# A change to a kernel

A Trainium2 kernel in raw Bass. Each change is traced through the code before it is run; then its result is given, and at the end why.

## The inputs

From the reference program:

~~~python
kernel_name = 'mk_adaln_d1_jaxref_r8_3aa023'
~~~

The reference program's inputs, by name, type and shape:

~~~text
L0_attn_x: float32 [4, 1024, 256]
L0_attn_Wk: float32 [256, 256]
L0_attn_bk: float32 [256]
L0_attn_Wv: float32 [256, 256]
L0_attn_bv: float32 [256]
L0_attn_Wr: float32 [256, 256]
L0_attn_br: float32 [256]
L0_attn_Wo: float32 [256, 256]
L0_attn_bo: float32 [256]
L0_attn_tmk: float32 [1, 1, 256]
L0_attn_tmv: float32 [1, 1, 256]
L0_attn_tmr: float32 [1, 1, 256]
L0_attn_time_decay: float32 [256]
L0_attn_time_first: float32 [256]
L0_ffn_gate_w: float32 [8, 256]
L0_ffn_Wg: float32 [8, 256, 64]
L0_ffn_Wu: float32 [8, 256, 64]
L0_ffn_Wd: float32 [8, 64, 256]
L0_ffn_sWg: float32 [256, 128]
L0_ffn_sWu: float32 [256, 128]
L0_ffn_sWd: float32 [128, 256]
L0_c: float32 [4, 256]
L0_wmod: float32 [256, 1536]
~~~

## The kernel

This version passes the check below. Parts that the changes do not touch are left out, as marked.

~~~python
from collections import namedtuple
from contextlib import ExitStack
import concourse.bass as bass
from concourse import mybir
ALU = mybir.AluOpType
ACT = mybir.ActivationFunctionType
AX = mybir.AxisListType
F32 = mybir.dt.float32
F32R = mybir.dt.float32r
P = 128
B, T, H = 4, 1024, 256
KH = H // P
CH = 512
TT = CH // P
NC = B * T // CH
E, M = 8, 64
NP = E * M // P
NB = NP + 1
EPS = 1e-5
START = -1e30
K, V, R, O = range(4)
NROWS = 26
EXP_SET = "natural_log_exp_and_others"
SILU_SET = "silu_and_others"
Chunk = namedtuple("Chunk", "n batch half")
def chunk(n):
    return Chunk(n, n // 2, n % 2) if 0 <= n < NC else None
def of_chunk(emit):
# ... lines 29 to 32 left out
def adaln_rwkv_moe(nc, x, Wk, bk, Wv, bv, Wr, br, Wo, bo, tmk, tmv, tmr, time_decay, time_first,
# ... lines 34 to 36 left out
    with ExitStack() as ctx:
        def sb(name, shape, dt=F32):
            return ctx.enter_context(nc.sbuf_tensor(name, shape, dt))
        def sem(name):
            return ctx.enter_context(nc.semaphore(name))
        ident = sb("ident", [P, P])
        sel = sb("sel", [2 * E, NP, P], F32R)
        prio = sb("prio", [P, TT, E])
        small = sb("small", [P, 3, TT])
        rows = sb("rows", [NROWS, P])
        cols = sb("cols", [P, NROWS])
        condT = sb("condT", [P, 2 * B])
        decay = sb("decay", [P, KH])
        fall = sb("fall", [P, KH])
        minus_tf = sb("minus_tf", [P, KH])
        half_br = sb("half_br", [P, KH])
        modc = sb("modc", [P, 4, KH, B])
# ... lines 54 to 57 left out
        WT = sb("WT", [P, 4, KH, H])
# ... lines 59 to 61 left out
        rest = sb("rest", [P, 3 * KH])
        w_up_h = sb("w_up_h", [P, KH, 2, NB * P], F32R)
        w_up_l = sb("w_up_l", [P, KH, 2, NB * P], F32R)
# ... lines 65 to 85 left out
        pool_n = sb("pool_n", [P, 2 * KH * CH])
        pool_g = sb("pool_g", [P, NB * CH])
        act = sb("act", [P, NB, CH])
        wmod_sb = pool_x[:, :].rearrange("p (k q) -> p k q", k=KH)
        x1 = [pool_x[:, h * TT * H:(h + 1) * TT * H].rearrange("p (t h) -> p t h", t=TT) for h in range(2)]
        x1.append(x1_third[:, :, :])
        h2 = pool_x[:, 2 * TT * H:].rearrange("p (k n) -> p k n", k=KH)
        w_nat = pool_n[:, :].rearrange("p (w a h) -> p w a h", w=4, a=KH)
        num = pool_n[:, 0:KH * CH].rearrange("p (k n) -> p k n", k=KH)
        den = pool_n[:, KH * CH:].rearrange("p (k n) -> p k n", k=KH)
        w_up = pool_g[:, :].rearrange("p (k g n) -> p k g n", k=KH, g=2)
        sg = pool_g[:, :].rearrange("p (e n) -> p e n", e=NB)
        sel_f = tmp[0:2 * E, 0, :].rearrange("p (i n) -> p i n", i=NP)
        rec = arg[:, 0, :, :]
        rw = num
        mm = [ctx.enter_context(nc.psum_tensor(f"mm{i}", [P, CH], F32)) for i in range(4)]
        yo = [ctx.enter_context(nc.psum_tensor(f"yo{i}", [P, CH], F32)) for i in range(2)]
        tp = ctx.enter_context(nc.psum_tensor("tp", [P, CH], F32))
        cb = ctx.enter_context(nc.psum_tensor("cb", [P, CH], F32))
        comb_bank = {1: cb, 2: cb, 3: cb, 4: tp}
        UP_BANK = (0, 1, 2, 3, 0, 3, 0, 1, 2, 0)
        PROJECT_BANK = (1, 2, 3, 1, 2, 3)
        MODS = (0, 1, 3, 4, 2, 5)
# ... lines 109 to 119 left out
                self.pool_step = sem(f"{name}_pool_step")
                self.rstd_done = sem(f"{name}_rstd_done")
                self.xn_done = sem(f"{name}_xn_done")
                self.turned = sem(f"{name}_turned")
                self.h_done = sem(f"{name}_h_done")
        norm1, norm2 = Norm("n1"), Norm("n2")
        rows_in, mod_in, mod2_in, sq_in, up_in, dn_in, gw_in = (
            sem(n) for n in ("rows_in", "mod_in", "mod2_in", "sq_in", "up_in", "dn_in", "gw_in"))
        consts_done, ident_done, sel_done = sem("consts_done"), sem("ident_done"), sem("sel_done")
        cols_turned, cols_done, cond_done, fall_done, consts2_done = (
            sem(n) for n in ("cols_turned", "cols_done", "cond_done", "fall_done", "consts2_done"))
        modc_mm, modc_done, gates_step, gates_done = (
            sem(n) for n in ("modc_mm", "modc_done", "gates_step", "gates_done"))
        w_turned, wt_done, gwt_done = sem("w_turned"), sem("wt_done"), sem("gwt_done")
        up_hi_done, up_lo_done = sem("up_hi_done"), sem("up_lo_done")
        x_loaded = [sem(f"x_loaded{h}") for h in range(2)]
# ... lines 136 to 146 left out
        bb_done = sem("bb_done")
        aa_done = sem("aa_done")
        part_done = sem("part_done")
# ... lines 150 to 173 left out
        prod_done = sem("prod_done")
        act_done = sem("act_done")
        down_mm = sem("down_mm")
        yT_done = sem("yT_done")
        down_turned = sem("down_turned")
        x2_done = sem("x2_done")
        col = {n: cols[:, 2 * B + KH * i:2 * B + KH * (i + 1)]
               for i, n in enumerate(("tmk", "tmv", "tmr", "bk", "bv", "br", "td", "tf", "bo"))}
        mix_cols = (col["tmk"], col["tmv"], col["tmr"])
        bias_cols = (col["bk"], col["bv"])
        ROUTE_STEPS = 18
        N_CONSTS2 = 4
        block = ctx.enter_context(nc.Block())
        def wait(eng, s, value):
            if value > 0:
                eng.wait_ge(s, value)
        @block.sync
        def _(sp):
            def load(c):
                wait(sp, x1_done, 2 * (c.n - 1))
                sp.dma_start(x_in[c.half][:, :, :], x_chunks[c.n]).then_inc(x_loaded[c.half], 16)
            def store(c):
                sp.wait_ge(x2_done, 2 * (c.n + 1))
                sp.dma_start(out_chunks[c.n], x1[c.n % 3][:, :, :]).then_inc(stored[c.n % 3], 16)
            load(chunk(0))
            for kc in range(KH):
                sp.dma_start(wmod_sb[:, kc, 0:2 * H], wmod[kc * P:(kc + 1) * P, 0:2 * H]).then_inc(mod_in, 16)
            for kc in range(KH):
                sp.dma_start(wmod_sb[:, kc, 2 * H:], wmod[kc * P:(kc + 1) * P, 2 * H:]).then_inc(mod2_in, 16)
            load(chunk(1))
            sp.dma_start(gw[:, :], gate_w).then_inc(gw_in, 16)
            for kc in range(KH):
                for g, (routed, shared) in enumerate(((Wg, sWg), (Wu, sWu))):
                    sp.dma_start(w_up[:, kc, g, P:].rearrange("p (e m) -> p e m", m=M),
                                 routed[:, kc * P:(kc + 1) * P, :].rearrange("e p m -> p e m")).then_inc(up_in, 16)
                    sp.dma_start(w_up[:, kc, g, 0:P], shared[kc * P:(kc + 1) * P, :]).then_inc(up_in, 16)
            sp.dma_start(w_dn[:, 1:, :], Wd.rearrange("(i e) m h -> (e m) i h", e=2)).then_inc(dn_in, 16)
            sp.dma_start(w_dn[:, 0, :], sWd).then_inc(dn_in, 16)
            load(chunk(2))
            for n in range(NC - 1):
# ... lines 214 to 217 left out
            for k in range(2):
                sp.wait_ge(x2_done, 2 * last.n + k + 1)
                sp.dma_start(out_chunks[last.n][:, 2 * k:2 * k + 2, :], x1[last.n % 3][:, 2 * k:2 * k + 2, :]
                             ).then_inc(stored[last.n % 3], 16)
            for h in range(3):
                sp.wait_ge(stored[h], 16 * len([n for n in range(NC) if n % 3 == h])
                           + (16 if last.n % 3 == h else 0))
        @block.gpsimd
        def _(pool):
            nc.gpsimd.memset(ident[:, :], 0.0).then_inc(consts_done, 1)
            nc.gpsimd.memset(sel_f[:, :, :], 0.0).then_inc(consts_done, 1)
            nc.gpsimd.memset(small[:, 0, :], EPS).then_inc(consts_done, 1)
            nc.gpsimd.memset(small[:, 1, :], -0.5).then_inc(consts_done, 1)
            nc.gpsimd.memset(small[:, 2, :], 0.0).then_inc(consts_done, 1)
            pool.wait_ge(consts_done, 5)
            nc.gpsimd.affine_select(out=ident[:, :], in_=ident[:, :], compare_op=ALU.not_equal, fill=1.0,
                                    base=0, pattern=[[-1, P]], channel_multiplier=1).then_inc(ident_done, 1)
            for part in range(2):
                wait(pool, sel_done, part)
                nc.gpsimd.affine_select(
                    out=sel_f[:, :, :].rearrange("p i (e m) -> p i e m", m=M),
# ... lines 239 to 241 left out
            def rstd(norm, c):
                wait(pool, norm.mv_done, TT * (c.n + 1))
                wait(pool, norm.xn_done, TT * c.n)
                nc.gpsimd.tensor_tensor(norm.ve[:, :], norm.mv[:, :, 1], small[:, 0, :], ALU.add
                                        ).then_inc(norm.pool_step, 1)
                pool.wait_ge(norm.pool_step, 3 * c.n + 1)
                nc.gpsimd.tensor_tensor(norm.rstd[:, :], norm.ve[:, :], small[:, 1, :], ALU.pow
                                        ).then_inc(norm.pool_step, 1)
                pool.wait_ge(norm.pool_step, 3 * c.n + 2)
                nc.gpsimd.tensor_tensor(norm.mr[:, :], norm.mv[:, :, 0], norm.rstd[:, :], ALU.mult
                                        ).then_inc(norm.pool_step, 1)
                pool.wait_ge(norm.pool_step, 3 * c.n + 3)
                nc.gpsimd.tensor_tensor(norm.shift[:, :], small[:, 2, :], norm.mr[:, :], ALU.subtract
                                        ).then_inc(norm.rstd_done, 1)
            rstd(norm1, chunk(0))
            rstd(norm1, chunk(1))
            for kc in range(KH):
                for gu in range(2):
                    pool.wait_ge(up_hi_done, 2 * kc + gu + 1)
                    nc.gpsimd.tensor_tensor(w_up_l[:, kc, gu, :], w_up[:, kc, gu, :],
                                            w_up_h[:, kc, gu, :].bitcast(F32), ALU.subtract
                                            ).then_inc(up_lo_done, 1)
            for n in range(NC):
                rstd(norm2, chunk(n))
                if chunk(n + 2):
                    rstd(norm1, chunk(n + 2))
        @block.scalar
        def _(ac):
            def normalise(norm, src, c):
                ac.wait_ge(norm.rstd_done, c.n + 1)
                wait(ac, norm.turned, KH * c.n)
# ... lines 273 to 276 left out
            @of_chunk
            def normalise1(c):
                normalise(norm1, x_in[c.half], c)
            @of_chunk
            def normalise2(c):
                normalise(norm2, x1[c.n % 3], c)
            def mod_of(n, kc, c):
                return modc[:, n, kc, c.batch:c.batch + 1]
            @of_chunk
            def affine1(c, kc):
                src = (tp, cb)[kc] if c.n == 0 else tp
                ac.wait_ge(norm1.turned, KH * c.n + kc + 1)
                wait(ac, mixed_done, 3 * KH * c.n)
                if c.n == 0:
                    ac.wait_ge(modc_done, 2)
                scale, shift = mod_of(1, kc, c), mod_of(0, kc, c)
                last = nc.scalar.activation(hT[c.half][:, kc, 1:CH + 1], src[:, :], ACT.Identity,
                                            bias=shift, scale=scale)
                if c.half == 0:
                    last = nc.scalar.activation(hT[1][:, kc, 0:1], src[:, CH - 1:CH], ACT.Identity,
                                                bias=shift, scale=scale)
                last.then_inc(norm1.h_done, 1)
            @of_chunk
            def affine2(c, kc):
# ... lines 301 to 308 left out
            @of_chunk
            def add_bias(c, j):
                w, kc = divmod(j, KH)
                ac.wait_ge(kvr_mm, 3 * KH * c.n + j + 1)
                nc.scalar.activation(kv[:, w, kc, :], mm[PROJECT_BANK[j]][:, :], ACT.Identity,
                                     bias=bias_cols[w][:, kc:kc + 1]).then_inc(kv_done, 1)
            @of_chunk
            def part_mix(c, w):
                if w == 0:
                    wait(ac, kvr_mm, 3 * KH * c.n)
                for kc in range(KH):
                    if w == 0:
                        ac.wait_ge(norm1.h_done, KH * c.n + kc + 1)
                    nc.scalar.activation(mixed[:, w, kc, :], hT[c.half][:, kc, 0:CH], ACT.Identity,
                                         scale=rest[:, KH * w + kc:KH * w + kc + 1]).then_inc(part_mixed, 1)
            def fall_of(c, j, h, sign, bias):
                ac.wait_ge(gain_done, KH * c.n + h + 1)
# ... lines 326 to 328 left out
            def state_falls(c, h):
                fall_of(c, 1, h, -1.0, decay)
                fall_of(c, 0, h, 1.0, fall)
            @of_chunk
            def state_exponentials(c, h):
                for n, j in enumerate((1, 0)):
                    ac.wait_ge(relu_done, 4 * KH * c.n + 2 * h + n + 1)
                    nc.scalar.activation(arg[:, j, h, :], arg[:, j, h, :], ACT.Exp, scale=-1.0
                                         ).then_inc(exp_done, 1)
# ... lines 338 to 343 left out
            def output_exponential(c, j):
                ac.wait_ge(relu_done, 4 * KH * c.n + KH * (j + 1))
                nc.scalar.activation(arg[:, j, :, :], arg[:, j, :, :], ACT.Exp, scale=-1.0).then_inc(exp_done, 1)
            @of_chunk
            def reciprocal_seed(c):
                ac.wait_ge(den_done, c.n + 1)
                nc.scalar.activation(rec, den, ACT.Ln).then_inc(ln_done, 1)
                ac.wait_ge(ln_done, c.n + 1)
                nc.scalar.activation(rec, rec, ACT.Exp, scale=-1.0).then_inc(rec_done, 1)
            @of_chunk
            def tanh_r(c):
                for kc in range(KH):
                    ac.wait_ge(kvr_mm, 3 * KH * c.n + 2 * KH + kc + 1)
                    nc.scalar.activation(sgm[:, kc, :], mm[PROJECT_BANK[4 + kc]][:, :], ACT.Tanh, scale=0.5,
                                         bias=half_br[:, kc:kc + 1]).then_inc(sgm_done, 1)
            @of_chunk
            def silu(c, e):
                ac.wait_ge(up_mm, 2 * (NB * c.n + e) + 1)
                nc.scalar.activation(sg[:, e, :], mm[UP_BANK[2 * e]][:, :], ACT.Silu).then_inc(silu_done, 1)
            @of_chunk
            def attn_out(c, oc):
                ac.wait_ge(attn_mm, KH * c.n + oc + 1)
                if c.n == 0:
                    ac.wait_ge(gates_done, 1)
                nc.scalar.activation(oT[:, oc, :], yo[oc][:, :], ACT.Identity,
                                     scale=gates[:, 0, oc, c.batch:c.batch + 1],
                                     bias=gate_bo[:, oc, c.batch:c.batch + 1]).then_inc(oT_done, 1)
# ... lines 371 to 376 left out
            def logits_out(c):
                ac.wait_ge(lgT_mm, c.n + 1)
                nc.scalar.activation(lgT[:, :], cb[0:2 * E, :], ACT.Identity).then_inc(lgT_done, 1)
            @of_chunk
            def gap_out(c):
                ac.wait_ge(gap_done, c.n + 1)
                nc.scalar.activation(r1[:, 3, :], r1[:, 2, :], ACT.Tanh, scale=0.5).then_inc(gap_tanh, 1)
            @of_chunk
            def comb_out(c):
                ac.wait_ge(comb_turned, c.n + 1)
                nc.scalar.activation(combT[:, :], cb[0:2 * E, :], ACT.Identity).then_inc(combT_done, 1)
            def split_up():
                ac.wait_ge(up_in, 8 * 16)
                for kc in range(KH):
                    for gu in range(2):
                        nc.scalar.activation(w_up_h[:, kc, gu, :], w_up[:, kc, gu, :], ACT.Identity
                                             ).then_inc(up_hi_done, 1)
            def step(n):
                before, prev, cur, nxt = (chunk(n + d) for d in (-2, -1, 0, 1))
                normalise1(nxt)
                affine2(prev, 0)
                affine2(prev, 1)
                reciprocal_seed(cur)
                affine1(nxt, 0)
                nc.scalar.preload_act_table_set(SILU_SET)
                tanh_r(cur)
                affine1(nxt, 1)
                if n == 0:
                    split_up()
                silu(prev, 0)
                logits_out(prev)
                part_mix(nxt, 0)
                down_out(before, 0)
                silu(prev, 1)
                part_mix(nxt, 1)
# ... lines 412 to 427 left out
                state_exponentials(nxt, 1)
                add_bias(nxt, 3)
                output_falls(nxt)
                normalise2(cur)
                output_exponential(nxt, 2)
                output_exponential(nxt, 3)
            for r0, src in ((0, cond), (8, tmk), (10, tmv), (12, tmr), (14, bk), (16, bv), (18, br),
                            (20, time_decay), (22, time_first)):
                n = src.shape[0]
                ac.dma_start(rows[r0:r0 + n, :], src).then_inc(rows_in, 16)
            ac.dma_start(rows[24:26, :], bo.rearrange("(a h) -> a h", h=P)).then_inc(rows_in, 16)
            for w, src in enumerate((Wk, Wv, Wr, Wo)):
                ac.dma_start(w_nat[:, w, :, :], src.rearrange("(a p) h -> p a h", p=P)).then_inc(sq_in, 16)
            nc.scalar.preload_act_table_set(SILU_SET)
            ac.wait_ge(cols_done, 1)
            nc.scalar.activation(condT[:, :], cols[:, 0:2 * B], ACT.Silu).then_inc(cond_done, 1)
            nc.scalar.preload_act_table_set(EXP_SET)
            nc.scalar.activation(fall[:, :], col["td"], ACT.Exp).then_inc(fall_done, 1)
            ac.wait_ge(consts2_done, N_CONSTS2)
            for kc in range(KH):
                affine1(chunk(0), kc)
            for w in range(3):
                part_mix(chunk(0), w)
# ... lines 451 to 459 left out
            output_exponential(chunk(0), 2)
            output_exponential(chunk(0), 3)
            ac.wait_ge(w_turned, 5)
            for dst in (gw_hl[:, :, 0:E], gwT[:, :, :]):
                nc.scalar.activation(dst, cb[:, 0:KH * E].rearrange("p (k e) -> p k e", k=KH),
                                     ACT.Identity).then_inc(gwt_done, 1)
            for n in range(NC + 2):
                step(n)
        @block.tensor
        def _(pe):
            def turn(norm, c, kc, dst):
                for t in range(TT):
                    last = nc.tensor.transpose(dst[:, t * P:(t + 1) * P], norm.xn[:, t, kc * P:(kc + 1) * P],
                                               ident[:, :])
                last.then_inc(norm.turned, 1)
            @of_chunk
            def turn1(c, kc):
                if kc == 0:
                    pe.wait_ge(norm1.xn_done, TT * (c.n + 1))
                    if c.n >= 2:
                        pe.wait_ge(norm2.h_done, KH * (c.n - 2) + 1)
                else:
                    pe.wait_ge(norm1.h_done, KH * c.n + 1)
                turn(norm1, c, kc, tp)
            @of_chunk
            def turn2(c):
                pe.wait_ge(norm2.xn_done, TT * (c.n + 1))
                if c.n:
                    pe.wait_ge(act_done, NP * c.n)
                else:
                    pe.wait_ge(norm1.h_done, KH * 2)
                turn(norm2, c, 0, tp)
                turn(norm2, c, 1, cb)
            @of_chunk
            def project(c, parts):
                for j in parts:
                    w, oc = divmod(j, KH)
                    if oc == 0:
                        pe.wait_ge(mixed_done, 3 * KH * c.n + KH * (w + 1))
                        if c.n == 0:
                            pe.wait_ge(wt_done, w + 1)
                    if j == 5:
                        pe.wait_ge(kv_done, 4 * c.n + 3)
                    elif c.n >= 2:
                        pe.wait_ge(*((prod_done, NB * (c.n - 2) + 1), (silu_done, NB * (c.n - 2) + 2),
                                     (prod_done, NB * (c.n - 2) + 3), (prod_done, NB * (c.n - 2) + 4),
                                     (silu_done, NB * (c.n - 2) + 5))[j])
                    elif j >= 3:
                        pe.wait_ge(kv_done, 4 * c.n + j - 2)
                    elif c.n == 1:
                        pe.wait_ge(*((kv_done, 4), (sgm_done, 1), (sgm_done, 2))[j])
                    for kc in range(KH):
                        last = nc.tensor.matmul(mm[PROJECT_BANK[j]][:, :], WT[:, w, kc, oc * P:(oc + 1) * P],
                                                mixed[:, w, kc, :], start=(kc == 0), stop=(kc == KH - 1))
                    last.then_inc(kvr_mm, 1)
            @of_chunk
            def attn(c):
                pe.wait_ge(rw_done, c.n + 1)
                if c.n == 0:
                    pe.wait_ge(wt_done, 4)
                    pe.wait_ge(gwt_done, 2)
                    pe.wait_ge(gates_done, 1)
                elif c.n == 1:
                    pe.wait_ge(x1_done, 2)
                else:
                    pe.wait_ge(yT_done, KH * (c.n - 1))
                for oc in range(KH):
                    for kc in range(KH):
                        last = nc.tensor.matmul(yo[oc][:, :], WT[:, O, kc, oc * P:(oc + 1) * P], rw[:, kc, :],
                                                start=(kc == 0), stop=(kc == KH - 1))
                    last.then_inc(attn_mm, 1)
# ... lines 531 to 617 left out
            def down(c, oc):
                if oc == 0:
                    pe.wait_ge(act_done, NP * (c.n + 1))
                    pe.wait_ge(prod_done, NB * (c.n + 1))
                    if c.n == 0:
                        pe.wait_ge(dn_in, 32)
                if c.n == NC - 1:
                    pe.wait_ge(x2_done, 2 * c.n - 1 + oc)
# ... lines 626 to 637 left out
            def step(n):
# ... lines 639 to 642 left out
                turn1(nxt, 1)
                logits(prev)
                up(prev, 2)
                up(prev, 3)
                turn_logits(prev)
                up(prev, 4)
                attn(cur)
                project(nxt, (0, 1))
                up(prev, 5)
                turn_down(before)
                up(prev, 6)
                turn_comb(prev)
                up(prev, 7)
                spread_comb(prev, 1)
# ... lines 657 to 668 left out
            def modulation(parts):
                for n, q in parts:
                    for oc in range(KH):
                        for kc in range(KH):
                            at = (n * KH + oc) * B
                            last = nc.tensor.matmul(
                                yo[0][:, at:at + B], wmod_sb[:, kc, q * H + oc * P:q * H + (oc + 1) * P],
                                condT[:, :].rearrange("p (b k) -> p k b", k=KH)[:, kc, :],
                                start=(kc == 0), stop=(kc == KH - 1))
                last.then_inc(modc_mm, 1)
            def turn_square(w, dst):
                for kc in range(KH):
                    for oc in range(KH):
                        last = nc.tensor.transpose(dst[:, kc * H + oc * P:kc * H + (oc + 1) * P],
                                                   w_nat[:, w, oc, kc * P:(kc + 1) * P], ident[:, :])
                last.then_inc(w_turned, 1)
            pe.wait_ge(ident_done, 1)
            pe.wait_ge(rows_in, 10 * 16)
            nc.tensor.transpose(mm[0][:, 0:NROWS], rows[:, :], ident[0:NROWS, 0:NROWS]).then_inc(cols_turned, 1)
            pe.wait_ge(cond_done, 1)
            pe.wait_ge(mod_in, 2 * 16)
            mods = list(enumerate(MODS))
            modulation(mods[:2])
            pe.wait_ge(norm1.xn_done, TT)
            turn(norm1, chunk(0), 0, tp)
            turn(norm1, chunk(0), 1, cb)
            pe.wait_ge(sq_in, 4 * 16)
            turn_square(K, mm[2])
            turn_square(V, mm[3])
            turn_square(R, yo[1])
            project(chunk(0), range(6))
            pe.wait_ge(mod2_in, 2 * 16)
            modulation(mods[2:])
            turn_square(O, yo[1])
            pe.wait_ge(gw_in, 16)
            for kc in range(KH):
                last = nc.tensor.transpose(cb[:, kc * E:(kc + 1) * E],
# ... lines 706 to 710 left out
        def _(ve):
            def stats(norm, src, c, ready):
                wait(ve, norm.rstd_done, c.n)
                wait(ve, ready[0], ready[1])
                for t in range(TT):
                    nc.vector.bn_stats(norm.stats[:, t, :], src[:, t, :]).then_inc(norm.bn_done, 1)
                ve.wait_ge(norm.bn_done, TT * (c.n + 1))
                nc.vector.memset(pace[:, :], 0.0)
                for t in range(TT):
                    nc.vector.bn_aggr(norm.mv[:, t, :], norm.stats[:, t, :]).then_inc(norm.mv_done, 1)
            @of_chunk
            def stats1(c):
                stats(norm1, x_in[c.half], c, (x_loaded[c.half], 16 * (c.batch + 1)))
            @of_chunk
            def mix(c, w):
                for kc in range(KH):
                    ve.wait_ge(part_mixed, 3 * KH * c.n + KH * w + kc + 1)
                    nc.vector.scalar_tensor_tensor(
                        out=mixed[:, w, kc, :], in0=hT[c.half][:, kc, 1:CH + 1],
                        scalar=mix_cols[w][:, kc:kc + 1], in1=mixed[:, w, kc, :],
                        op0=ALU.mult, op1=ALU.add).then_inc(mixed_done, 1)
            @of_chunk
            def scan_max(c, h):
                if h == 0:
                    if c.half:
                        nc.vector.tensor_copy(state[:, :, :, 0:1], state[:, :, :, CH:CH + 1]).then_inc(seed_done, 1)
                    else:
                        nc.vector.memset(state[:, 0, :, 0:1], START)
                        nc.vector.memset(state[:, 1:3, :, 0:1], 0.0).then_inc(seed_done, 1)
                    ve.wait_ge(seed_done, c.n + 1)
                ve.wait_ge(kv_done, 4 * c.n + h + 1)
                nc.vector.tensor_tensor_scan(state[:, 0, h, 1:CH + 1],
                                             decay[:, h:h + 1].to_broadcast([P, CH]),
                                             kv[:, K, h, :], state[:, 0, h, 0:1], ALU.add, ALU.max
                                             ).then_inc(pp_done, 1)
                ve.wait_ge(pp_done, KH * c.n + h + 1)
                nc.vector.tensor_tensor(tmp[:, h, :], kv[:, K, h, :], state[:, 0, h, 0:CH],
                                        ALU.subtract).then_inc(gain_done, 1)
# ... lines 749 to 751 left out
            def scan_sums(c, h):
                ve.wait_ge(kv_done, 4 * c.n + KH + h + 1)
                ve.wait_ge(exp_done, 6 * c.n + 2 * h + 1)
                nc.vector.tensor_tensor(ev[:, h, :], arg[:, 1, h, :], kv[:, V, h, :], ALU.mult
                                        ).then_inc(ev_done, 1)
                ve.wait_ge(exp_done, 6 * c.n + 2 * h + 2)
                nc.vector.tensor_tensor_scan(state[:, 2, h, 1:CH + 1], arg[:, 0, h, :], arg[:, 1, h, :],
                                             state[:, 2, h, 0:1], ALU.mult, ALU.add).then_inc(bb_done, 1)
                ve.wait_ge(ev_done, KH * c.n + h + 1)
                nc.vector.tensor_tensor_scan(state[:, 1, h, 1:CH + 1], arg[:, 0, h, :], ev[:, h, :],
                                             state[:, 1, h, 0:1], ALU.mult, ALU.add).then_inc(aa_done, 1)
            @of_chunk
            def out_sums(c, n):
                if n == 0:
                    ve.wait_ge(exp_done, 6 * c.n + 5)
                    ve.wait_ge(bb_done, KH * (c.n + 1))
                    nc.vector.tensor_tensor(den, e1_out, bb_prev, ALU.mult).then_inc(part_done, 1)
                elif n == 1:
                    ve.wait_ge(exp_done, 6 * c.n + 6)
                    ve.wait_ge(part_done, 3 * c.n + 1)
                    nc.vector.tensor_tensor(den, den, e2_out, ALU.add).then_inc(den_done, 1)
                elif n == 2:
                    ve.wait_ge(aa_done, KH * (c.n + 1))
                    wait(ve, attn_mm, KH * c.n)
                    nc.vector.tensor_tensor(num, e1_out, aa_prev, ALU.mult).then_inc(part_done, 1)
                elif n == 3:
                    nc.vector.tensor_tensor(ev[:, :, :], e2_out, v_all, ALU.mult).then_inc(part_done, 1)
                else:
                    ve.wait_ge(part_done, 3 * c.n + 3)
                    nc.vector.tensor_tensor(num, num, ev[:, :, :], ALU.add).then_inc(num_done, 1)
            @of_chunk
            def divide(c, n):
                if n == 0:
                    ve.wait_ge(rec_done, c.n + 1)
                    nc.vector.tensor_tensor(tmp[:, :, :], den, rec, ALU.mult).then_inc(newton_done, 1)
                elif n == 1:
                    ve.wait_ge(num_done, c.n + 1)
                    nc.vector.tensor_tensor(ev[:, :, :], num, rec, ALU.mult).then_inc(newton_done, 1)
                elif n == 2:
                    ve.wait_ge(newton_done, 3 * c.n + 2)
                    nc.vector.scalar_tensor_tensor(out=num, in0=tmp[:, :, :], scalar=2.0, in1=ev[:, :, :],
                                                   op0=ALU.subtract, op1=ALU.mult).then_inc(newton_done, 1)
                else:
                    ve.wait_ge(newton_done, 3 * c.n + 3)
                    ve.wait_ge(sgm_done, KH * (c.n + 1))
                    nc.vector.scalar_tensor_tensor(out=rw, in0=sgm[:, :, :], scalar=1.0, in1=num,
                                                   op0=ALU.add, op1=ALU.mult).then_inc(rw_done, 1)
            @of_chunk
            def residual1(c, k):
                if k == 0:
                    wait(ve, stored[c.n % 3], 16 * (c.n // 3))
                ve.wait_ge(attn_turned, 2 * c.n + k + 1)
                nc.vector.tensor_tensor(
                    x1[c.n % 3][:, 2 * k:2 * k + 2, :], yo[k][:, :].rearrange("p (t h) -> p t h", t=2),
                    x_in[c.half][:, 2 * k:2 * k + 2, :], ALU.add).then_inc(x1_done, 1)
# ... lines 807 to 818 left out
            def route(c, first, end):
# ... lines 820 to 822 left out
                V = nc.vector
# ... lines 824 to 882 left out
            def weigh(c, e):
                ve.wait_ge(comb_mm, NP * c.n + e)
                ve.wait_ge(prod_done, NB * c.n + e + 1)
                nc.vector.tensor_tensor(act[:, e, :], comb_bank[e][:, :], sg[:, e, :], ALU.mult).then_inc(act_done, 1)
            @of_chunk
            def stats2(c):
                stats(norm2, x1[c.n % 3], c, (x1_done, 2 * (c.n + 1)))
            def step(n):
                before, prev, cur, nxt, after = (chunk(n + d) for d in (-2, -1, 0, 1, 2))
                divide(cur, 0)
                divide(cur, 1)
                divide(cur, 2)
                divide(cur, 3)
                mix(nxt, 0)
# ... lines 897 to 924 left out
                out_sums(nxt, 4)
            for e in range(E):
                nc.vector.memset(prio[:, :, e], float(E - e))
            nc.vector.memset(hT[0][:, :, 0:1], 0.0)
            ve.wait_ge(sel_done, 2)
            nc.vector.tensor_copy(sel[:, :, :], sel_f[:, :, :])
            ve.wait_ge(cols_turned, 1)
            nc.vector.tensor_copy(cols[:, :], mm[0][:, 0:NROWS]).then_inc(cols_done, 1)
            stats1(chunk(0))
            ve.wait_ge(cols_done, 1)
            nc.vector.tensor_scalar(rest[:, :], cols[:, 2 * B:2 * B + 3 * KH], -1.0, 1.0, ALU.mult, ALU.add
                                    ).then_inc(consts2_done, 1)
            nc.vector.tensor_scalar(minus_tf[:, :], col["tf"], -1.0, None, ALU.mult).then_inc(consts2_done, 1)
            nc.vector.tensor_scalar(half_br[:, :], col["br"], 0.5, None, ALU.mult).then_inc(consts2_done, 1)
            ve.wait_ge(norm1.rstd_done, 1)
            for t in range(TT):
                nc.vector.tensor_scalar(norm1.xn[:, t, :], x_in[0][:, t, :], norm1.rstd[:, t:t + 1],
                                        norm1.shift[:, t:t + 1], ALU.mult, ALU.add).then_inc(norm1.xn_done, 1)
            ve.wait_ge(fall_done, 1)
            nc.vector.tensor_scalar(decay[:, :], fall[:, :], -1.0, None, ALU.mult).then_inc(consts2_done, 1)
            def modulation(n):
                nc.vector.tensor_scalar(modc[:, n, :, :],
                                        yo[0][:, n * KH * B:(n + 1) * KH * B].rearrange("p (k b) -> p k b", b=B),
                                        float(n % 2), None, ALU.add).then_inc(modc_done, 1)
            def square(w, src):
                ve.wait_ge(w_turned, w + 1)
                nc.vector.tensor_scalar(WT[:, w, :, :], src[:, :].rearrange("p (k h) -> p k h", k=KH),
                                        -0.5 if w == O else 1.0, None, ALU.mult).then_inc(wt_done, 1)
            ve.wait_ge(modc_mm, 1)
            modulation(0)
            modulation(1)
            square(K, mm[2])
            square(V, mm[3])
            mix(chunk(0), 0)
            square(R, yo[1])
            mix(chunk(0), 1)
            mix(chunk(0), 2)
            ve.wait_ge(consts2_done, N_CONSTS2)
            scan_max(chunk(0), 0)
            scan_max(chunk(0), 1)
            stats1(chunk(1))
            scan_sums(chunk(0), 0)
            ve.wait_ge(modc_mm, 2)
            modulation(2)
            modulation(3)
            raw = yo[0][:, 4 * KH * B:6 * KH * B].rearrange("p (g k b) -> p g k b", g=2, b=B)
            nc.vector.tensor_scalar(gate_sign[:, :, :, :], raw, 0.0, 2.0, ALU.is_ge, ALU.mult).then_inc(gates_step, 1)
            ve.wait_ge(gates_step, 1)
            nc.vector.tensor_scalar(gate_sign[:, :, :, :], gate_sign[:, :, :, :], -1.0, None, ALU.add
                                    ).then_inc(gates_step, 1)
            ve.wait_ge(gates_step, 2)
            nc.vector.tensor_tensor(gates[:, :, :, :], raw, gate_sign[:, :, :, :], ALU.mult).then_inc(gates_step, 1)
            scan_sums(chunk(0), 1)
            ve.wait_ge(gates_step, 3)
            nc.vector.scalar_tensor_tensor(out=gates[:, :, :, :], in0=gates[:, :, :, :], scalar=0.25,
                                           in1=gate_sign[:, :, :, :], op0=ALU.max, op1=ALU.mult
                                           ).then_inc(gates_step, 1)
            square(O, yo[1])
            out_sums(chunk(0), 0)
            ve.wait_ge(gates_step, 4)
            nc.vector.tensor_tensor(gate_bo[:, :, :], gates[:, 0, :, :],
                                    col["bo"].unsqueeze(2).to_broadcast([P, KH, B]), ALU.mult
                                    ).then_inc(gates_done, 1)
            for n in range(1, 5):
                out_sums(chunk(0), n)
            ve.wait_ge(gwt_done, 2)
            nc.vector.tensor_tensor(gw_hl[:, :, E:2 * E], gwT[:, :, :], gw_hl[:, :, 0:E].bitcast(F32),
                                    ALU.subtract).then_inc(gwt_done, 1)
            for n in range(NC + 2):
                step(n)
_INS = ['L0_attn_x', 'L0_attn_Wk', 'L0_attn_bk', 'L0_attn_Wv', 'L0_attn_bv', 'L0_attn_Wr', 'L0_attn_br',
        'L0_attn_Wo', 'L0_attn_bo', 'L0_attn_tmk', 'L0_attn_tmv', 'L0_attn_tmr', 'L0_attn_time_decay',
        'L0_attn_time_first', 'L0_ffn_gate_w', 'L0_ffn_Wg', 'L0_ffn_Wu', 'L0_ffn_Wd', 'L0_ffn_sWg',
        'L0_ffn_sWu', 'L0_ffn_sWd', 'L0_c', 'L0_wmod']
_ROWS = {'L0_attn_bk', 'L0_attn_bv', 'L0_attn_br', 'L0_attn_tmk', 'L0_attn_tmv', 'L0_attn_tmr',
         'L0_attn_time_decay', 'L0_attn_time_first', 'L0_c'}
def kernel(**inputs):
# ... lines 1002 to 1007 left out
    for name in _INS:
# ... lines 1009 to 1012 left out
        args.append(nc.dram_tensor(f"in_{name}_dram", a.shape, _mybir.dt.from_np(a.dtype), kind="ExternalInput").ap())
    out = nc.dram_tensor("out_0_dram", (B, T, H), F32, kind="ExternalOutput").ap()
# ... lines 1015 to 1018 left out
~~~

## The check

Each version is built for the chip and then run in the instruction-level simulator with its race detector on. The run must end, and the outputs must be finite and agree with the reference within bounds. A version can fail by a data race, a semaphore race, a deadlock, NaN or inf, wrong values, a read of memory that it has not written, or a refusal by the build. The simulator fills memory that was never written with NaN and refuses most reads of bytes that still belong to an earlier tile. The race detector takes semaphore waits and drains, with what follows from them, as order. Queue order serves between TensorE's matmuls and transposes, except in the row-tile case below; on another engine it does not order a compute instruction's write after an earlier compute instruction's read, whatever the distance. It also counts as data races, when nothing orders them, two engines on one PSUM bank and 32-partition quadrant, reads included; two matmuls from different row tiles of one tiling mode into one bank and quadrant; and two Pool instructions in which different Q7 cores both read or both write the same 16 partitions, the cores being counted from each operand's start partition. A wait on an engine's compute instruction covers its earlier compute instructions. Most reads of SBUF or PSUM bytes last written under another tensor's name are refused, padding included.

## Change 1, to the kernel above

~~~diff
--- before.py
+++ after.py
@@ -19,7 +19,7 @@
 EPS = 1e-5
 START = -1e30
 K, V, R, O = range(4)
-NROWS = 26
+NROWS = 18
 EXP_SET = "natural_log_exp_and_others"
 SILU_SET = "silu_and_others"
 Chunk = namedtuple("Chunk", "n batch half")
@@ -44,6 +44,7 @@
         prio = sb("prio", [P, TT, E])
         small = sb("small", [P, 3, TT])
         rows = sb("rows", [NROWS, P])
+        cond_rows = sb("cond_rows", [2 * B, P])
         cols = sb("cols", [P, NROWS])
         condT = sb("condT", [P, 2 * B])
         decay = sb("decay", [P, KH])
@@ -90,7 +91,7 @@
         x1 = [pool_x[:, h * TT * H:(h + 1) * TT * H].rearrange("p (t h) -> p t h", t=TT) for h in range(2)]
         x1.append(x1_third[:, :, :])
         h2 = pool_x[:, 2 * TT * H:].rearrange("p (k n) -> p k n", k=KH)
-        w_nat = pool_n[:, :].rearrange("p (w a h) -> p w a h", w=4, a=KH)
+        w_nat = act[:, 0:4, :].rearrange("p w (a h) -> p w a h", a=KH)
         num = pool_n[:, 0:KH * CH].rearrange("p (k n) -> p k n", k=KH)
         den = pool_n[:, KH * CH:].rearrange("p (k n) -> p k n", k=KH)
         w_up = pool_g[:, :].rearrange("p (k g n) -> p k g n", k=KH, g=2)
@@ -123,9 +124,11 @@
                 self.turned = sem(f"{name}_turned")
                 self.h_done = sem(f"{name}_h_done")
         norm1, norm2 = Norm("n1"), Norm("n2")
-        rows_in, mod_in, mod2_in, sq_in, up_in, dn_in, gw_in = (
-            sem(n) for n in ("rows_in", "mod_in", "mod2_in", "sq_in", "up_in", "dn_in", "gw_in"))
+        cond_in, rows_in, mod_in, mod2_in, up_in, dn_in, gw_in = (
+            sem(n) for n in ("cond_in", "rows_in", "mod_in", "mod2_in", "up_in", "dn_in", "gw_in"))
         consts_done, ident_done, sel_done = sem("consts_done"), sem("ident_done"), sem("sel_done")
+        sq_in = [sem(f"sq_in{w}") for w in range(4)]
+        cond_turned = sem("cond_turned")
         cols_turned, cols_done, cond_done, fall_done, consts2_done = (
             sem(n) for n in ("cols_turned", "cols_done", "cond_done", "fall_done", "consts2_done"))
         modc_mm, modc_done, gates_step, gates_done = (
@@ -177,7 +180,7 @@
         yT_done = sem("yT_done")
         down_turned = sem("down_turned")
         x2_done = sem("x2_done")
-        col = {n: cols[:, 2 * B + KH * i:2 * B + KH * (i + 1)]
+        col = {n: cols[:, KH * i:KH * (i + 1)]
                for i, n in enumerate(("tmk", "tmv", "tmr", "bk", "bv", "br", "td", "tf", "bo"))}
         mix_cols = (col["tmk"], col["tmv"], col["tmr"])
         bias_cols = (col["bk"], col["bv"])
@@ -198,8 +201,14 @@
             load(chunk(0))
             for kc in range(KH):
                 sp.dma_start(wmod_sb[:, kc, 0:2 * H], wmod[kc * P:(kc + 1) * P, 0:2 * H]).then_inc(mod_in, 16)
+            for w, src in enumerate((Wk, Wv, Wr)):
+                sp.dma_start(w_nat[:, w, :, :], src.rearrange("(a p) h -> p a h", p=P)).then_inc(sq_in[w], 16)
+            for r0, src in ((6, bk), (8, bv), (10, br), (14, time_first)):
+                sp.dma_start(rows[r0:r0 + KH, :], src).then_inc(rows_in, 16)
+            sp.dma_start(rows[16:18, :], bo.rearrange("(a h) -> a h", h=P)).then_inc(rows_in, 16)
             for kc in range(KH):
                 sp.dma_start(wmod_sb[:, kc, 2 * H:], wmod[kc * P:(kc + 1) * P, 2 * H:]).then_inc(mod2_in, 16)
+            sp.dma_start(w_nat[:, O, :, :], Wo.rearrange("(a p) h -> p a h", p=P)).then_inc(sq_in[O], 16)
             load(chunk(1))
             sp.dma_start(gw[:, :], gate_w).then_inc(gw_in, 16)
             for kc in range(KH):
@@ -255,12 +264,6 @@
                                         ).then_inc(norm.rstd_done, 1)
             rstd(norm1, chunk(0))
             rstd(norm1, chunk(1))
-            for kc in range(KH):
-                for gu in range(2):
-                    pool.wait_ge(up_hi_done, 2 * kc + gu + 1)
-                    nc.gpsimd.tensor_tensor(w_up_l[:, kc, gu, :], w_up[:, kc, gu, :],
-                                            w_up_h[:, kc, gu, :].bitcast(F32), ALU.subtract
-                                            ).then_inc(up_lo_done, 1)
             for n in range(NC):
                 rstd(norm2, chunk(n))
                 if chunk(n + 2):
@@ -284,7 +287,7 @@
                 return modc[:, n, kc, c.batch:c.batch + 1]
             @of_chunk
             def affine1(c, kc):
-                src = (tp, cb)[kc] if c.n == 0 else tp
+                src = (tp, cb)[kc] if c.n < 2 else tp
                 ac.wait_ge(norm1.turned, KH * c.n + kc + 1)
                 wait(ac, mixed_done, 3 * KH * c.n)
                 if c.n == 0:
@@ -385,12 +388,39 @@
             def comb_out(c):
                 ac.wait_ge(comb_turned, c.n + 1)
                 nc.scalar.activation(combT[:, :], cb[0:2 * E, :], ACT.Identity).then_inc(combT_done, 1)
-            def split_up():
+            def split_up(kc):
                 ac.wait_ge(up_in, 8 * 16)
-                for kc in range(KH):
-                    for gu in range(2):
-                        nc.scalar.activation(w_up_h[:, kc, gu, :], w_up[:, kc, gu, :], ACT.Identity
-                                             ).then_inc(up_hi_done, 1)
+                for gu in range(2):
+                    nc.scalar.activation(w_up_h[:, kc, gu, :], w_up[:, kc, gu, :], ACT.Identity
+                                         ).then_inc(up_hi_done, 1)
+            def first_step():
+                cur, nxt = chunk(0), chunk(1)
+                normalise1(nxt)
+                reciprocal_seed(cur)
+                affine1(nxt, 0)
+                affine1(nxt, 1)
+                part_mix(nxt, 0)
+                nc.scalar.preload_act_table_set(SILU_SET)
+                tanh_r(cur)
+                part_mix(nxt, 1)
+                part_mix(nxt, 2)
+                add_bias(nxt, 0)
+                split_up(0)
+                add_bias(nxt, 1)
+                split_up(1)
+                attn_out(cur, 0)
+                attn_out(cur, 1)
+                state_falls(nxt, 0)
+                nc.scalar.preload_act_table_set(EXP_SET)
+                state_exponentials(nxt, 0)
+                add_bias(nxt, 2)
+                state_falls(nxt, 1)
+                state_exponentials(nxt, 1)
+                add_bias(nxt, 3)
+                output_falls(nxt)
+                normalise2(cur)
+                output_exponential(nxt, 2)
+                output_exponential(nxt, 3)
             def step(n):
                 before, prev, cur, nxt = (chunk(n + d) for d in (-2, -1, 0, 1))
                 normalise1(nxt)
@@ -401,8 +431,6 @@
                 nc.scalar.preload_act_table_set(SILU_SET)
                 tanh_r(cur)
                 affine1(nxt, 1)
-                if n == 0:
-                    split_up()
                 silu(prev, 0)
                 logits_out(prev)
                 part_mix(nxt, 0)
@@ -431,17 +459,14 @@
                 normalise2(cur)
                 output_exponential(nxt, 2)
                 output_exponential(nxt, 3)
-            for r0, src in ((0, cond), (8, tmk), (10, tmv), (12, tmr), (14, bk), (16, bv), (18, br),
-                            (20, time_decay), (22, time_first)):
-                n = src.shape[0]
-                ac.dma_start(rows[r0:r0 + n, :], src).then_inc(rows_in, 16)
-            ac.dma_start(rows[24:26, :], bo.rearrange("(a h) -> a h", h=P)).then_inc(rows_in, 16)
-            for w, src in enumerate((Wk, Wv, Wr, Wo)):
-                ac.dma_start(w_nat[:, w, :, :], src.rearrange("(a p) h -> p a h", p=P)).then_inc(sq_in, 16)
+            ac.dma_start(cond_rows[:, :], cond).then_inc(cond_in, 16)
+            for r0, src in ((0, tmk), (2, tmv), (4, tmr), (12, time_decay)):
+                ac.dma_start(rows[r0:r0 + KH, :], src).then_inc(rows_in, 16)
             nc.scalar.preload_act_table_set(SILU_SET)
+            ac.wait_ge(cond_turned, 1)
+            nc.scalar.activation(condT[:, :], mm[0][:, 0:2 * B], ACT.Silu).then_inc(cond_done, 1)
+            nc.scalar.preload_act_table_set(EXP_SET)
             ac.wait_ge(cols_done, 1)
-            nc.scalar.activation(condT[:, :], cols[:, 0:2 * B], ACT.Silu).then_inc(cond_done, 1)
-            nc.scalar.preload_act_table_set(EXP_SET)
             nc.scalar.activation(fall[:, :], col["td"], ACT.Exp).then_inc(fall_done, 1)
             ac.wait_ge(consts2_done, N_CONSTS2)
             for kc in range(KH):
@@ -463,7 +488,8 @@
             for dst in (gw_hl[:, :, 0:E], gwT[:, :, :]):
                 nc.scalar.activation(dst, cb[:, 0:KH * E].rearrange("p (k e) -> p k e", k=KH),
                                      ACT.Identity).then_inc(gwt_done, 1)
-            for n in range(NC + 2):
+            first_step()
+            for n in range(1, NC + 2):
                 step(n)
         @block.tensor
         def _(pe):
@@ -478,9 +504,11 @@
                     pe.wait_ge(norm1.xn_done, TT * (c.n + 1))
                     if c.n >= 2:
                         pe.wait_ge(norm2.h_done, KH * (c.n - 2) + 1)
+                elif c.n == 1:
+                    pe.wait_ge(gwt_done, 2)
                 else:
                     pe.wait_ge(norm1.h_done, KH * c.n + 1)
-                turn(norm1, c, kc, tp)
+                turn(norm1, c, kc, cb if kc == 1 and c.n == 1 else tp)
             @of_chunk
             def turn2(c):
                 pe.wait_ge(norm2.xn_done, TT * (c.n + 1))
@@ -646,8 +674,12 @@
                 up(prev, 3)
                 turn_logits(prev)
                 up(prev, 4)
-                attn(cur)
-                project(nxt, (0, 1))
+                if n == 0:
+                    project(nxt, (0, 1))
+                    attn(cur)
+                else:
+                    attn(cur)
+                    project(nxt, (0, 1))
                 up(prev, 5)
                 turn_down(before)
                 up(prev, 6)
@@ -677,23 +709,25 @@
                                 start=(kc == 0), stop=(kc == KH - 1))
                 last.then_inc(modc_mm, 1)
             def turn_square(w, dst):
+                pe.wait_ge(sq_in[w], 16)
                 for kc in range(KH):
                     for oc in range(KH):
                         last = nc.tensor.transpose(dst[:, kc * H + oc * P:kc * H + (oc + 1) * P],
                                                    w_nat[:, w, oc, kc * P:(kc + 1) * P], ident[:, :])
                 last.then_inc(w_turned, 1)
             pe.wait_ge(ident_done, 1)
-            pe.wait_ge(rows_in, 10 * 16)
-            nc.tensor.transpose(mm[0][:, 0:NROWS], rows[:, :], ident[0:NROWS, 0:NROWS]).then_inc(cols_turned, 1)
+            pe.wait_ge(cond_in, 16)
+            nc.tensor.transpose(mm[0][:, 0:2 * B], cond_rows[:, :], ident[0:2 * B, 0:2 * B]).then_inc(cond_turned, 1)
             pe.wait_ge(cond_done, 1)
             pe.wait_ge(mod_in, 2 * 16)
             mods = list(enumerate(MODS))
             modulation(mods[:2])
+            pe.wait_ge(rows_in, 9 * 16)
+            nc.tensor.transpose(mm[1][:, 0:NROWS], rows[:, :], ident[0:NROWS, 0:NROWS]).then_inc(cols_turned, 1)
+            turn_square(K, mm[2])
             pe.wait_ge(norm1.xn_done, TT)
             turn(norm1, chunk(0), 0, tp)
             turn(norm1, chunk(0), 1, cb)
-            pe.wait_ge(sq_in, 4 * 16)
-            turn_square(K, mm[2])
             turn_square(V, mm[3])
             turn_square(R, yo[1])
             project(chunk(0), range(6))
@@ -887,6 +921,37 @@
             @of_chunk
             def stats2(c):
                 stats(norm2, x1[c.n % 3], c, (x1_done, 2 * (c.n + 1)))
+            def low_up():
+                for kc in range(KH):
+                    for gu in range(2):
+                        ve.wait_ge(up_hi_done, 2 * kc + gu + 1)
+                        nc.vector.tensor_tensor(w_up_l[:, kc, gu, :], w_up[:, kc, gu, :],
+                                                w_up_h[:, kc, gu, :].bitcast(F32), ALU.subtract
+                                                ).then_inc(up_lo_done, 1)
+            def first_step():
+                cur, nxt, after = chunk(0), chunk(1), chunk(2)
+                divide(cur, 0)
+                divide(cur, 1)
+                mix(nxt, 0)
+                divide(cur, 2)
+                divide(cur, 3)
+                mix(nxt, 1)
+                scan_max(nxt, 0)
+                mix(nxt, 2)
+                scan_max(nxt, 1)
+                low_up()
+                residual1(cur, 0)
+                residual1(cur, 1)
+                stats2(cur)
+                stats1(after)
+                scan_sums(nxt, 0)
+                scan_sums(nxt, 1)
+                out_sums(nxt, 0)
+                out_sums(nxt, 1)
+                low_part(cur)
+                out_sums(nxt, 2)
+                out_sums(nxt, 3)
+                out_sums(nxt, 4)
             def step(n):
                 before, prev, cur, nxt, after = (chunk(n + d) for d in (-2, -1, 0, 1, 2))
                 divide(cur, 0)
@@ -928,20 +993,18 @@
             nc.vector.memset(hT[0][:, :, 0:1], 0.0)
             ve.wait_ge(sel_done, 2)
             nc.vector.tensor_copy(sel[:, :, :], sel_f[:, :, :])
-            ve.wait_ge(cols_turned, 1)
-            nc.vector.tensor_copy(cols[:, :], mm[0][:, 0:NROWS]).then_inc(cols_done, 1)
             stats1(chunk(0))
-            ve.wait_ge(cols_done, 1)
-            nc.vector.tensor_scalar(rest[:, :], cols[:, 2 * B:2 * B + 3 * KH], -1.0, 1.0, ALU.mult, ALU.add
-                                    ).then_inc(consts2_done, 1)
-            nc.vector.tensor_scalar(minus_tf[:, :], col["tf"], -1.0, None, ALU.mult).then_inc(consts2_done, 1)
-            nc.vector.tensor_scalar(half_br[:, :], col["br"], 0.5, None, ALU.mult).then_inc(consts2_done, 1)
             ve.wait_ge(norm1.rstd_done, 1)
             for t in range(TT):
                 nc.vector.tensor_scalar(norm1.xn[:, t, :], x_in[0][:, t, :], norm1.rstd[:, t:t + 1],
                                         norm1.shift[:, t:t + 1], ALU.mult, ALU.add).then_inc(norm1.xn_done, 1)
-            ve.wait_ge(fall_done, 1)
-            nc.vector.tensor_scalar(decay[:, :], fall[:, :], -1.0, None, ALU.mult).then_inc(consts2_done, 1)
+            ve.wait_ge(cols_turned, 1)
+            nc.vector.tensor_copy(cols[:, :], mm[1][:, 0:NROWS]).then_inc(cols_done, 1)
+            ve.wait_ge(cols_done, 1)
+            nc.vector.tensor_scalar(rest[:, :], cols[:, 0:3 * KH], -1.0, 1.0, ALU.mult, ALU.add
+                                    ).then_inc(consts2_done, 1)
+            nc.vector.tensor_scalar(minus_tf[:, :], col["tf"], -1.0, None, ALU.mult).then_inc(consts2_done, 1)
+            nc.vector.tensor_scalar(half_br[:, :], col["br"], 0.5, None, ALU.mult).then_inc(consts2_done, 1)
             def modulation(n):
                 nc.vector.tensor_scalar(modc[:, n, :, :],
                                         yo[0][:, n * KH * B:(n + 1) * KH * B].rearrange("p (k b) -> p k b", b=B),
@@ -953,6 +1016,8 @@
             ve.wait_ge(modc_mm, 1)
             modulation(0)
             modulation(1)
+            ve.wait_ge(fall_done, 1)
+            nc.vector.tensor_scalar(decay[:, :], fall[:, :], -1.0, None, ALU.mult).then_inc(consts2_done, 1)
             square(K, mm[2])
             square(V, mm[3])
             mix(chunk(0), 0)
@@ -964,6 +1029,9 @@
             scan_max(chunk(0), 1)
             stats1(chunk(1))
             scan_sums(chunk(0), 0)
+            scan_sums(chunk(0), 1)
+            for n in range(5):
+                out_sums(chunk(0), n)
             ve.wait_ge(modc_mm, 2)
             modulation(2)
             modulation(3)
@@ -974,23 +1042,20 @@
                                     ).then_inc(gates_step, 1)
             ve.wait_ge(gates_step, 2)
             nc.vector.tensor_tensor(gates[:, :, :, :], raw, gate_sign[:, :, :, :], ALU.mult).then_inc(gates_step, 1)
-            scan_sums(chunk(0), 1)
+            square(O, yo[1])
             ve.wait_ge(gates_step, 3)
             nc.vector.scalar_tensor_tensor(out=gates[:, :, :, :], in0=gates[:, :, :, :], scalar=0.25,
                                            in1=gate_sign[:, :, :, :], op0=ALU.max, op1=ALU.mult
                                            ).then_inc(gates_step, 1)
-            square(O, yo[1])
-            out_sums(chunk(0), 0)
             ve.wait_ge(gates_step, 4)
             nc.vector.tensor_tensor(gate_bo[:, :, :], gates[:, 0, :, :],
                                     col["bo"].unsqueeze(2).to_broadcast([P, KH, B]), ALU.mult
                                     ).then_inc(gates_done, 1)
-            for n in range(1, 5):
-                out_sums(chunk(0), n)
             ve.wait_ge(gwt_done, 2)
             nc.vector.tensor_tensor(gw_hl[:, :, E:2 * E], gwT[:, :, :], gw_hl[:, :, 0:E].bitcast(F32),
                                     ALU.subtract).then_inc(gwt_done, 1)
-            for n in range(NC + 2):
+            first_step()
+            for n in range(1, NC + 2):
                 step(n)
 _INS = ['L0_attn_x', 'L0_attn_Wk', 'L0_attn_bk', 'L0_attn_Wv', 'L0_attn_bv', 'L0_attn_Wr', 'L0_attn_br',
         'L0_attn_Wo', 'L0_attn_bo', 'L0_attn_tmk', 'L0_attn_tmv', 'L0_attn_tmr', 'L0_attn_time_decay',
~~~

### Trace

1. Hunks in order.
 - `NROWS` 26→18; new `cond_rows` [8,128]; `rows` and `cols` shrink.
 - `w_nat` moves from `pool_n` to `act[:, 0:4, :]`.
 - `sq_in` becomes four semaphores; `cond_in` and `cond_turned` are new; `col` offsets lose `2 * B`.
 - SP now loads Wk, Wv, Wr, five row pieces and Wo.
 - Pool loses the `w_up_l` loop; DVE gains `low_up`.
 - `affine1` and `turn1` use `cb` for chunk 1, kc 1, with a wait on `gwt_done` 2.
 - ACT and DVE gain `first_step`; `split_up` takes kc.
 - PE at n == 0 puts `project(nxt, (0, 1))` before `attn(cur)`; its prologue transposes cond to `mm[0]` and rows to `mm[1]`.
 - The DVE prologue is reordered (`stats1`, `cols`, `decay`, `out_sums`, `square(O)`).

2. Row layout. SP writes rows 6, 8, 10, 14 and 16:18; ACT writes 0, 2, 4 and 12. Pairs in `col` order: tmk 0, tmv 2, tmr 4, bk 6, bv 8, br 10, td 12, tf 14, bo 16, so 18 rows all written. DMAs: 4+1+4 = 9, and PE waits `rows_in` 9*16, the full total. `rest` reads `cols[:, 0:3 * KH]`, which is tmk/tmv/tmr. `cond_rows` gets 8 rows and `condT` is `mm[0][:, 0:2 * B]`, the same column order as before. All indices agree.

3. Is `w_nat` in `act` legal? `act` is [128,5,512]; 512 = 2*256, so the view is [128,4,2,256]. The DMAs write it before any printed use of `act`. PE waits `sq_in[w]` 16, each semaphore having one DMA. The printed writer, `weigh`, runs on DVE from step 1; DVE has by then passed `w_turned` 4 in `square(O, yo[1])`, and that covers all four squares' reads. Other writers of `act` may sit in omitted lines, but chunk 0's expert work comes as `prev` at step 1.

4. Space: `cond_rows` adds 512 bytes per partition and `cols` returns 32. The total cannot be formed; the growth is small.

5. PSUM in the prologue.
 - `mm[0]`: PE writes, ACT reads, and the next printed use is an up bank for chunk 0, far later.
 - `mm[1]`: DVE copies `cols` from it. Can `project(chunk(0))` j=0 overwrite it too soon? It waits `mixed_done` 2, incremented by DVE after the `cols` copy. Ordered.
 - `mm[2]`: `square(K)` reads; j=1 follows `wt_done` 1.
 - `mm[3]`: j=2 waits `wt_done` 2.
 - `yo[1]`: O is turned there after project has waited `wt_done` 3, so R's read is over.
 - `yo[0]`: the second modulation is after the same wait, hence after DVE's `modulation(0)` and `modulation(1)`.

6. Prologue cycle? PE: cond, `cond_done`, mod, rows, `cols_turned`, K, then `xn_done` 4. DVE: stats, Pool's rstd, xn, then `cols_turned`. DVE's xn needs only x, `sel_done` and Pool. ACT: `cond_turned`, then `cols_done`, then fall, then `consts2_done` 4. DVE makes three increments, passes `modc_mm` 1 (already issued by PE before rows), waits `fall_done`, and makes the fourth. No cycle. DVE still waits `consts2_done` before `scan_max`, which reads `decay`; ACT waits 4 too.

7. `sel_f` lives in `tmp`. DVE's `tensor_copy` to `sel` reads it, and `scan_max` later writes `tmp`. DVE queue order does not order that write. `ve.wait_ge(cols_done, 1)` waits on a later DVE instruction and covers the copy.

8. `out_sums(chunk(0), ...)` before the gates. It needs `exp_done` 5 and 6 from ACT's prologue exponentials, which come before ACT's `w_turned` 5 wait. PE's O turn needs nothing from these. `num` and `den` occupy `pool_n`, which no longer holds `w_nat`, so writing them before O is turned is harmless.

9. Gates chain: steps 1, 2, 3, 4 are each waited before their consumer. `attn(chunk 0)` waits `wt_done` 4 (read of `yo[1]`) and `gates_done` 1 (reads of `yo[0]`), whatever the new place of `square(O)`.

10. `cb` for chunk 1. Prior contents are the gate transposes, read by two ACT activations each incrementing `gwt_done`; DVE's third increment waits for 2. So PE's wait of 2 means both reads finished. ACT then reads `cb` after `norm1.turned` 4. The next `cb` write printed is `turn2(chunk 0)`, waiting `norm1.h_done` 4, both `affine1` reads. For chunk 2, `affine1` returns to `tp`; `turn1(2, 0)` waits `norm2.h_done` 1 and kc 1 waits `norm1.h_done` 5. `turn1(1, 0)` into `tp` waits `xn_done` 8, an ACT increment after `affine1(chunk 0)`.

11. DVE `first_step` hazards.
 - `mix(nxt, 0)` between divides: `part_mix(1, 0)` waits `kvr_mm` 6, so `mixed` is free.
 - `scan_max(1, 0)` seeds `state`, whose earlier cells `out_sums` read; `divide(0, 1)` waited `num_done` 1, covering those reads. It rewrites `tmp`, read by `divide(0, 2)`; `divide(0, 3)` waited `newton_done` 3.
 - ACT's `state_falls(1, 0)` overwrites `arg`, which contains `rec`; it waits `gain_done` 3, after both divides.
 - `add_bias(1, 0)` overwrites `kv`: it waits `kvr_mm` 7, which follows `mixed_done` 8, a DVE increment after all chunk 0 readers on DVE.
 - `scan_sums(1, 0)` overwrites `ev`, covered by `newton_done` 3. `out_sums(1, 2)` overwrites `num`, waiting `attn_mm` 2.

12. Deadlock at step 0? ACT reaches `add_bias(1, 0)` after tanh and all three `part_mix`, none needing more than `kvr_mm` 6 and `h_done` 4. PE's j=0 waits `mixed_done` 8 and `kv_done` 4; j=1 waits `sgm_done` 1, already issued. DVE's `scan_max(1, 0)` waits `kv_done` 5 before `mix(nxt, 2)`, whose absence holds up neither j=0 nor j=1. `divide(0, 3)` waits `sgm_done` 2; ACT's tanh needs only `kvr_mm` 5 and 6. PE `attn(0)` needs `rw_done` 1 and `gates_done`, both reached. `low_up` waits `up_hi_done` up to 4; `split_up(1)` sits behind `add_bias(1, 1)`, needing `kvr_mm` 8, fine. `attn_out` follows. Later j=5 needs `kv_done` 7, from `add_bias(1, 2)` behind `gain_done` 3 only. PE's placement of `turn_attn` is left out, but ACT issues `attn_out` before `add_bias(1, 2)`, so either placement relative to j=2 works.

13. `low_up`: both inputs in SBUF at partition 0, output F32R like the existing `gw_hl` subtraction. ACT's writes are awaited one by one. `silu` overwrites `w_up` through `sg`; it needs `up_mm`, and the PE wait on `up_lo_done` is in omitted `up` lines; the increments still total 4, as Pool's did. `low_part` is also left out; if it needs chunk 0's `affine2`, ACT's `first_step` does not wait for it.

14. Activation tables: `reciprocal_seed` runs under EXP from the prologue; tanh follows the SILU preload as before; the exponentials follow EXP. Falls before EXP are in omitted lines; the Trainium skill says cheap functions such as relu appear in every set.

15. Weighing: no fault was followed to failure. The riskiest new access is `cb` for chunk 1, closed by `pe.wait_ge(gwt_done, 2)` and `turn2`'s wait on `norm1.h_done` 4. The remaining risk lies in the omitted step orders and aliases. A pass is expected.

Verdict before the run: it passes the check (chance of passing: 83 in 100).

### Result

The version passed the check. It also gave the right result on a Trainium2 chip.

## Why change 1 passed

A near version failed with a data race:

~~~text
RaceCondition: Single-core race (core 0)
WRITE(pool_n) without proper synchronization with prior op READ(pool_n) which is PE instruction #59, but this WRITE is only synchronized with PE instructions through #38.
Prior Instruction I-1206 :  PE Matmult wait:S[sq_in3]>=16 out=[dt.float32@yo1_set:[[512, 128], [1, 128]]] in=[dt.float32@ident_set:[[128, 128], [1, 128]], dt.float32@pool_n_set+1536:[[2048, 128], [1, 128]]] start_tensor_calc=True stop_tensor_calc=True is_transpose=True tile_size=(128, 128) tile_position=(0, 0) 
[cut]
~~~

From that version to this one:

~~~diff
--- before.py
+++ after.py
@@ -92,5 +92,5 @@
         x1.append(x1_third[:, :, :])
         h2 = pool_x[:, 2 * TT * H:].rearrange("p (k n) -> p k n", k=KH)
-        w_nat = pool_n[:, :].rearrange("p (w a h) -> p w a h", w=4, a=KH)
+        w_nat = act[:, 0:4, :].rearrange("p w (a h) -> p w a h", a=KH)
         num = pool_n[:, 0:KH * CH].rearrange("p (k n) -> p k n", k=KH)
         den = pool_n[:, KH * CH:].rearrange("p (k n) -> p k n", k=KH)
~~~

The easiest place to break is the moved `out_sums(chunk(0), n)` loop. It now runs on VectorE before `square(O, yo[1])`, so VectorE has waited `w_turned` only to 3 when it writes `den` and `num`, both views of `pool_n`. The transposes of Wo may then still be running on TensorE.

The changed line `w_nat = act[:, 0:4, :]...` keeps this safe: those transposes read `act`, which `out_sums` does not write. The printed writer of `act`, `weigh`, comes in a later step, after VectorE has waited `w_turned` 4 in `square(O, yo[1])`.

The near version differs in that line alone and keeps `w_nat` in `pool_n`. Its message names a transpose waiting `sq_in3` >= 16 and reading `pool_n` from element 1536, which is w = 3, Wo. `den` covers elements 1024 to 2047. The write is cut from the message; it is likely `den` in `out_sums(chunk(0), 0)`, which waits only `exp_done` and `bb_done`. Neither follows from the transposes of Wo.

In the kernel before the change `w_nat` also lay in `pool_n`, but `square(O, yo[1])` with its `w_turned` wait stood before `out_sums(chunk(0), 0)`. The deciding rule, from the check and the message: a write after another engine's read needs an order made by semaphores.

The trace in hindsight. The forecast was right. Step 8 decided it: `pool_n` "no longer holds `w_nat`", so early writes to `num` and `den` harm nothing; step 3 closed the new home in `act`.

Step 12 is false in "behind `gain_done` 3 only". Before `add_bias(1, 2)` ACT also passes `attn_mm` 1 and 2 and `gates_done` 1 in `attn_out`, then `relu_done` 9 and 10 in `state_exponentials`.

Steps 10, 12 and 13 rested partly on left-out lines: who increments `xn_done`, where `turn_attn` stands, and what `low_part` waits for. The pass settles these doubts for the simulator, and the chip run gave the right result.

To carry over. When writes to a shared buffer move ahead of a semaphore wait, check which reads of the old contents that wait covered, and whether the old contents have moved to a buffer whose next writer still comes after it.
